# A change to a kernel

A Trainium2 kernel in raw Bass. Each change is traced through the code before it is run; then its result is given, and at the end why.

## The inputs

From the reference program:

~~~python
kernel_name = 'mk_recurrent_d1_jaxref_r8_c84225'
_drawn_inputs = setup_inputs
def setup_inputs(seed: int=0):
    np.random.seed(seed)
    _w = jnp.asarray
    def _L0_attn_setup():
        import jax, jax.numpy as jnp
        import numpy as np
        H = 16
        EPS = 1e-12
        def _l2norm(t):
            n = jnp.sqrt(jnp.sum(t * t, axis=-1, keepdims=True))
            return t / jnp.maximum(n, EPS)
        key = jax.random.key(seed)
        ks = jax.random.split(key, 7)
        B, L, D = (2, 256, 128)
        s = 0.02
        return {'x': jax.random.normal(ks[0], (B, L, D), dtype=jnp.float32), 'Wq': jax.random.normal(ks[1], (D, D), dtype=jnp.float32) * s, 'Wk': jax.random.normal(ks[2], (D, D), dtype=jnp.float32) * s, 'Wv': jax.random.normal(ks[3], (D, D), dtype=jnp.float32) * s, 'Wo': jax.random.normal(ks[4], (D, D), dtype=jnp.float32) * s, 'Wb': jax.random.normal(ks[5], (D, H), dtype=jnp.float32) * s, 'bb': jnp.zeros((H,), dtype=jnp.float32)}
    _L0_attn_in = _L0_attn_setup()
    def _L0_ffn_setup():
        import jax, jax.numpy as jnp
        import numpy as np
        B, S, D, F, E = (8, 128, 128, 512, 8)
        EPS = 1e-05
        key = jax.random.key(seed)
        ks = jax.random.split(key, 4)
        s = 0.02
        return {'input_features': jax.random.normal(ks[0], (B, S, D), jnp.float32), 'centroids': jax.random.normal(ks[1], (E, D), jnp.float32) * 0.1, 'ln_g': jnp.ones((E, D), jnp.float32), 'ln_b': jnp.zeros((E, D), jnp.float32), 'w1': jax.random.normal(ks[2], (E, D, F), jnp.float32) * s, 'b1': jnp.zeros((E, F), jnp.float32), 'w2': jax.random.normal(ks[3], (E, F, D), jnp.float32) * s, 'b2': jnp.zeros((E, D), jnp.float32)}
    _L0_ffn_in = _L0_ffn_setup()
    _d = {'L0_attn_x': _L0_attn_in['x'], 'L0_attn_Wq': _L0_attn_in['Wq'], 'L0_attn_Wk': _L0_attn_in['Wk'], 'L0_attn_Wv': _L0_attn_in['Wv'], 'L0_attn_Wo': _L0_attn_in['Wo'], 'L0_attn_Wb': _L0_attn_in['Wb'], 'L0_attn_bb': _L0_attn_in['bb'], 'L0_ffn_centroids': _L0_ffn_in['centroids'], 'L0_ffn_ln_g': _L0_ffn_in['ln_g'], 'L0_ffn_ln_b': _L0_ffn_in['ln_b'], 'L0_ffn_w1': _L0_ffn_in['w1'], 'L0_ffn_b1': _L0_ffn_in['b1'], 'L0_ffn_w2': _L0_ffn_in['w2'], 'L0_ffn_b2': _L0_ffn_in['b2']}
    _x0 = _d['L0_attn_x']
    _d['L0_attn_x'] = jax.random.normal(jax.random.fold_in(jax.random.key(seed), 1), (8, 512, 128), dtype=_x0.dtype)
    del _x0
    return _d
def setup_inputs(seed=0):
    import zlib
    import numpy as np
    out = dict(_drawn_inputs(seed))
    spreads = {'L0_attn_bb': (0.0, 0.746),
     'L0_ffn_ln_g': (1.0, 0.6),
     'L0_ffn_ln_b': (0.0, 0.8),
     'L0_ffn_b1': (0.0, 0.8),
     'L0_ffn_b2': (0.0, 0.586)}
    factors = {'L0_attn_Wb': 5.661, 'L0_ffn_centroids': 3.4, 'L0_ffn_w1': 6.354, 'L0_ffn_w2': 4.988}
    for name, (base, spread) in spreads.items():
        noise = np.random.default_rng([zlib.crc32(name.encode()), seed]).standard_normal(out[name].shape)
        drawn = base * np.exp(spread * noise) if base else spread * noise
        out[name] = jnp.asarray(drawn.astype(out[name].dtype))
    for name, factor in factors.items():
        out[name] = (out[name] * factor).astype(out[name].dtype)
    return out
~~~

## The kernel

This version passes the check below. Parts that the changes do not touch are left out, as marked.

~~~python
from contextlib import ExitStack
import concourse.bass as bass
from concourse import mybir
F32 = mybir.dt.float32
BF16 = mybir.dt.bfloat16
I32 = mybir.dt.int32
ALU = mybir.AluOpType
ACT = mybir.ActivationFunctionType
AX = mybir.AxisListType
P = 128
D = 128
H, DH = 16, 8
SEQS, SEQ = 8, 512
NT = SEQS * SEQ // P
TPS = SEQ // P
E, F = 8, 512
FC = F // P
TOKENS = NT * P
SLOTS = NT + E - 1
LEAD = 3
ALL = SLOTS + LEAD
KVW = DH * H * DH
BANK = 512
CQ, CK, CV, CB, CA = 0, D, 2 * D, 3 * D, 3 * D + H
PW = CA + E
RX, RALPHA, RSC1, RSH1, RSC2, RSH2, RS = 0, D, D + 1, D + 2, D + 3, D + 4, D + 5
HALF_ROW = RS
RW = 2 * HALF_ROW
LN_EPS = 1e-5
NORM_EPS2 = 1e-24
NOWHERE = 8192.0
RB = 3
RG = 12
EARLY = 6
FIRST = 3
def build(nc, x, wq, wk, wv, wo, wb, bb, cent, ln_g, ln_b, w1, b1, w2, b2, out):
    rows_dram = nc.dram_tensor("token_rows", (TOKENS, RW), F32).ap()
    first_dram = nc.dram_tensor("token_rows_first_units", (TOKENS, HALF_ROW), F32).ap()
# ... lines 39 to 41 left out
    with ctx:
        def sb(name, shape, dt=F32):
            return ctx.enter_context(nc.sbuf_tensor(name, shape, dt))
        def sem(name):
            return ctx.enter_context(nc.semaphore(name))
        row = sb("row", [P, NT, RW])
        proj = sb("proj", [P, NT, PW])
        wcat = sb("wcat", [D, PW])
        wo_sb = sb("wo_sb", [D, D])
        small = sb("small", [3 * E, D])
        gb = sb("gb", [D, 2 * E])
        bb_bc = sb("bb_bc", [P, H])
        w1_sb = sb("w1_sb", [D, E, F])
        w2_sb = sb("w2_sb", [P, E, FC, D])
        b1_bc = sb("b1_bc", [P, E, F])
        b2_bc = sb("b2_bc", [P, E, D])
        col = sb("col", [P, D])
        colhead = sb("colhead", [P, H, DH])
        pidx = sb("pidx", [P, 1])
# ... lines 61 to 68 left out
        ident = sb("ident", [P, P])
        tri = sb("tri", [P, P])
        before = sb("before", [P, P], BF16)
# ... lines 72 to 100 left out
        nothing = sb("nothing", [P, ALL])
# ... lines 102 to 106 left out
        scmp = sb("scmp", [1, ALL, E - 1])
        sexp = sb("sexp", [1, ALL])
        sexp_i = sb("sexp_i", [1, ALL], I32)
        WORK = max(RB * (2 * F + 5 * D), NT * (3 * H + 2 * E + P // 2 + 3 * ALL // 2))
        work = sb("work", [P, WORK])
        used = [0]
        def part(words):
            used[0] += words
            assert used[0] <= WORK
            return work[:, used[0] - words:used[0]]
# ... lines 117 to 127 left out
        rg = proj
        used[0] = 0
        xl, xlT, y, sg, o = (part(RB * D).rearrange("p (r c) -> p r c", r=RB) for _ in range(5))
        h = part(RB * F).rearrange("p (r f) -> p r f", r=RB)
        hT = part(RB * F).rearrange("p (r c t) -> p r c t", r=RB, c=FC)
        xn = proj[:, RG:2 * RG, 0:D]
        u = kv[:, 0, 0:RB * D].rearrange("p (r c) -> p r c", r=RB)
        bank = ctx.enter_context(nc.psum_tensor("bank", [P, 8, BANK], F32))
        prefix = bank[:, 0:4, :].rearrange("p (i a) c -> p i (a c)", i=2)
        small_ps = bank[:, 6, 0:3 * E]
        ranks_ps = bank[:, 6, 0:(NT + 1) * E]
        rank_ps, total_ps = ranks_ps[:, 0:NT * E], ranks_ps[:, NT * E:]
        inv_ps = bank[:, 7, 0:2 * ALL]
        st_ps = bank[:, 4, 0:D]
        qT_ps = bank[:, 5, 0:P]
        aT_ps = bank[:, 6, 0:P]
        s_ps = bank[:, 7, 0:D]
        h_ps = [bank[:, i, :] for i in (0, 1, 2)]
        hT_ps = [bank[:, i, :] for i in (3, 4, 6)]
        xlT_ps = bank[:, 5, 0:P]
        y_ps = bank[:, 7, 0:D]
        names = """w_in small_in bb_in wo_in ffn_in iota_ok const_ok small_T small_ok dv
            st1_ok var1_ok sqrt1_ok scale1_ok xs_ok xs_act_ok st2_ok xT_ps_ok xT_ok pj_ps_ok pj_ok sq_ok
            sum_ok ss_ok ln2_ok logit_ok lnk_ok lnq_ok r2_ok sig_ok mx_ok alpha_ok pl bvs_ok q_scale_ok scalars_ok
            oh_ok rank_ok digits_ok valid_ok oneh_ok apart_ok ohb_ok inv_ok inv_read idx_ok
            bv_ok qn_ok kv_ok pre_ok m_ok red_ok qk_ok qT_ps_ok qT_ok st_ps_ok st_ok aT_ps_ok aT_ok s_ps_ok s_ok rows_x_out rows_out
            xn_ok xl_ok xlT_ps_ok xlT_ok h_ps_ok h_ok hT_ps_ok hT_ok y_ps_ok y1_ok z_ok u_ok sg_ok y2_ok o_ok o_free"""
        S = {n: sem(n) for n in names.split()}
        (w_in, small_in, bb_in, wo_in, ffn_in, iota_ok, const_ok, small_T, small_ok, dv,
         st1_ok, var1_ok, sqrt1_ok, scale1_ok, xs_ok, xs_act_ok, st2_ok, xT_ps_ok, xT_ok, pj_ps_ok, pj_ok, sq_ok,
         sum_ok, ss_ok, ln2_ok, logit_ok, lnk_ok, lnq_ok, r2_ok, sig_ok, mx_ok, alpha_ok, pl, bvs_ok, q_scale_ok, scalars_ok,
         oh_ok, rank_ok, digits_ok, valid_ok, oneh_ok, apart_ok, ohb_ok, inv_ok, inv_read, idx_ok,
         bv_ok, qn_ok, kv_ok, pre_ok, m_ok, red_ok, qk_ok, qT_ps_ok, qT_ok, st_ps_ok, st_ok, aT_ps_ok, aT_ok, s_ps_ok,
         s_ok, rows_x_out, rows_out,
         xn_ok, xl_ok, xlT_ps_ok, xlT_ok, h_ps_ok, h_ok, hT_ps_ok, hT_ok, y_ps_ok, y1_ok, z_ok, u_ok, sg_ok, y2_ok,
         o_ok, o_free) = S.values()
        x_in = [sem(f"x_in{i}") for i in range(SEQS // 2)]
        gath = [sem(f"gath{i}") for i in range(RG)]
        scat = [sem(f"scat{i}") for i in range(RB)]
        def real(s):
            return not isinstance(s, int) or 0 <= s < SLOTS
        def ahead(eng, *values):
            return [v if isinstance(v, int) else eng.snap(v) for v in values]
        def slot_steps(eng, step, keep, ahead_by):
            known = {}
            def expert_of(s, k):
                if k not in known:
                    at = sexp_i[0:1, s:s + 1] if isinstance(s, int) else sexp_i[0:1, bass.ds(s, 1)]
                    known[k] = eng.value_load(at, min_val=0, max_val=E - 1)
                return known[k]
            for s in range(FIRST):
                step(s, s, 0, expert_of)
            carried = {k: eng.alloc_register(f"expert_{k}") for k in range(FIRST - keep, FIRST + ahead_by)}
            for k, reg in carried.items():
                eng.reg_mov(reg, expert_of(k, k))
            with eng.Fori(0, (SLOTS - FIRST) // RG) as it:
                known.clear()
                for k, reg in carried.items():
                    known[k] = eng.snap(reg, min_val=0, max_val=E - 1)
                for k in range(FIRST, FIRST + RG):
                    step(it * RG + k, k, it, expert_of)
                for k, reg in carried.items():
                    eng.reg_mov(reg, expert_of(it * RG + k + RG, k + RG))
            known.clear()
            for k, reg in carried.items():
                known[SLOTS - FIRST + k] = eng.snap(reg, min_val=0, max_val=E - 1)
            for s in range(SLOTS, SLOTS + FIRST):
                step(s, s, 0, expert_of)
# ... lines 196 to 198 left out
        def _(sp):
            for i in range(SEQS // 2):
                two = slice(i * 2 * TPS, (i + 1) * 2 * TPS)
                sp.dma_start(row[:, two, RX:RX + D], xt[:, two, :]).then_inc(x_in[i], 16)
            sp.dma_start(bb_bc[:, :], bb.partition_broadcast(P)).then_inc(bb_in, 16)
            sp.wait_ge(w_in, 64)
            sp.dma_start(wo_sb[:, :], wo).then_inc(wo_in, 16)
            sp.dma_start(w1_sb[:, :, :], w1.rearrange("e d f -> d e f")).then_inc(ffn_in, 16)
            sp.dma_start(w2_sb[:, :, :, :], w2.rearrange("e (c p) d -> p e c d", p=P)).then_inc(ffn_in, 16)
            sp.dma_start(b1_bc[:, :, :], b1.partition_broadcast(P)).then_inc(ffn_in, 16)
            sp.dma_start(b2_bc[:, :, :], b2.partition_broadcast(P)).then_inc(ffn_in, 16)
            sp.wait_ge(alpha_ok, 1)
            sp.wait_ge(scalars_ok, 1)
            sp.dma_start(first_dram.rearrange("(n p) c -> p n c", p=P), row[:, :, 0:RS]).then_inc(rows_x_out, 16)
            with sp.Fori(0, SEQS) as b:
                sp.wait_ge(s_ok, b * TPS + TPS)
                sp.dma_start(rows_dram[bass.ds(b * SEQ, SEQ), :].rearrange("(j p) c -> p j c", p=P),
                             row[:, bass.ds(b * TPS, TPS), :]).then_inc(rows_out, 16)
        @block.gpsimd
        def _(pool):
            g = nc.gpsimd
            def iota(ap, pattern, base=0, per_partition=0):
                return g.iota(ap, pattern, base=base, channel_multiplier=per_partition, allow_small_or_imprecise_dtypes=True)
# ... lines 222 to 228 left out
            iota(tileno[:, :], [[1, NT]])
            iota(slotno[:, :], [[1, ALL]]).then_inc(iota_ok, 1)
            def squares(b, i, width):
                pool.wait_ge(pj_ok, b * TPS + TPS + TPS)
                pool.wait_ge(sum_ok, b + 1)
                p4 = proj[:, bass.ds(b * TPS, TPS), CQ:CQ + width]
                g.tensor_tensor(sq[i][:, :, 0:width], p4, p4, ALU.mult).then_inc(sq_ok, 1)
# ... lines 236 to 250 left out
            def scale_values(b):
                v4 = proj[:, bass.ds(b * TPS, TPS), CV:CV + D].rearrange("p j (h e) -> p j h e", e=DH)
                g.tensor_tensor(v4, v4, rnorm[:, bass.ds(b * TPS, TPS), 1, :].unsqueeze(3).to_broadcast([P, TPS, H, DH]),
                                ALU.mult).then_inc(bv_ok, 1)
            def norm_queries(b):
                q4 = proj[:, bass.ds(b * TPS, TPS), CQ:CQ + D].rearrange("p j (h d) -> p j h d", d=DH)
                g.tensor_tensor(q4, q4, rnorm[:, bass.ds(b * TPS, TPS), 0, :].unsqueeze(3).to_broadcast([P, TPS, H, DH]),
                                ALU.mult).then_inc(qn_ok, 1)
# ... lines 259 to 286 left out
            def gather(s, to, source, index):
                g.indirect_dma_start(rg[:, s % RG, to], None, source[:, :],
                                     bass.IndirectOffsetOnAxis(ap=index[:, s:s + 1], axis=0)).then_inc(gath[s % RG], 16)
            def write(s):
                if s >= 2:
                    pool.wait_ge(scat[(s - 2) % RB], 16 * ((s - 2) // RB) + 16)
                    pool.sem_inc(o_free, 1)
                pool.wait_ge(o_ok, s + 1)
                g.indirect_dma_start(out_rows[:, :], bass.IndirectOffsetOnAxis(ap=sidx[:, s:s + 1], axis=0),
                                     o[:, s % RB, :], None, bounds_check=TOKENS - 1,
                                     oob_is_err=False).then_inc(scat[s % RB], 16)
            for s in range(EARLY):
                gather(s, slice(0, RS), first_dram, gidx)
            pool.wait_ge(rows_out, 16 * SEQS)
            for s in range(EARLY):
                gather(EARLY + s, slice(0, RW), rows_dram, gidx)
                pool.wait_ge(gath[s], 16)
                gather(s, slice(RS, RW), units_dram, uidx)
                if s >= 3:
# ... lines 306 to 313 left out
            for r in range(RB):
                pool.wait_ge(scat[r], 16 * ((SLOTS - r + RB - 1) // RB))
        @block.scalar
        def _(act):
            a = nc.scalar
            act.dma_start(small[0:E, :], cent).then_inc(small_in, 16)
            act.dma_start(small[E:2 * E, :], ln_g).then_inc(small_in, 16)
            act.dma_start(small[2 * E:3 * E, :], ln_b).then_inc(small_in, 16)
            act.dma_start(wcat[:, CQ:CQ + D], wq).then_inc(w_in, 16)
            act.dma_start(wcat[:, CK:CK + D], wk).then_inc(w_in, 16)
            act.dma_start(wcat[:, CV:CV + D], wv).then_inc(w_in, 16)
            act.dma_start(wcat[:, CB:CB + H], wb).then_inc(w_in, 16)
            act.preload_act_table_set("natural_log_exp_and_others")
            act.wait_ge(small_T, 1)
            a.copy(wcat[:, CA:CA + E], small_ps[:, 0:E])
            a.copy(gb[:, :], small_ps[:, E:3 * E]).then_inc(small_ok, 1)
            def rough_scale_1(i):
                n = halves[i]
                act.wait_ge(var1_ok, i + 1)
                a.activation(tmp[:, n], var1[:, n], ACT.Ln).then_inc(sqrt1_ok, 1)
                act.wait_ge(sqrt1_ok, 2 * i + 1)
                a.activation(row[:, n, RSC1], tmp[:, n], ACT.Exp, scale=-0.5).then_inc(sqrt1_ok, 1)
# ... lines 336 to 338 left out
            def xn_of(b, i, j):
                r = row[:, bass.ds(b * TPS + j, 1), :].rearrange("p o c -> p (o c)")
                a.activation(xs[i][:, j, :], r[:, RX:RX + D], ACT.Identity, bias=r[:, RSH1:RSH1 + 1],
                             scale=r[:, RSC1:RSC1 + 1]).then_inc(xs_act_ok, 1)
            def out_xT(c, j):
                act.wait_ge(xT_ps_ok, c)
                a.copy(xT[:, j % 2, :], bank[:, 4 + j % 2, 0:P]).then_inc(xT_ok, 1)
            def sequence(b, i, more_xn, more_xT):
                n = b * TPS
# ... lines 348 to 350 left out
                for j in range(TPS):
# ... lines 352 to 357 left out
                    act.wait_ge(pj_ps_ok, c[j])
                    a.copy(proj[:, bass.ds(n + j, 1), :], bank[:, j:j + 1, 0:PW]).then_inc(pj_ok, 1)
                    if j == 1 and isinstance(b, int) and b == 0:
                        rough_scale_1(1)
# ... lines 362 to 385 left out
            def out_s(n, c, r):
                act.wait_ge(s_ps_ok, c)
                a.copy(row[:, bass.ds(n, 1), RS:RS + D], s_ps.unsqueeze(1)).then_inc(s_ok, 1)
            def out_aT(c, r):
                act.wait_ge(aT_ps_ok, c)
                a.copy(aT[:, r, :], aT_ps).then_inc(aT_ok, 1)
            def stage(n, j):
                a.copy(qk[:, j % 2:j % 2 + 1, :], proj[:, bass.ds(n, 1), CQ:CQ + 2 * D]).then_inc(qk_ok, 1)
            def partition_one_hot(n):
                if not isinstance(n, int) or n:
                    act.wait_ge(ohb_ok, n)
                a.activation(apart, col[:, :], ACT.Square, bias=pb[:, bass.ds(n, 1)], scale=-1.0).then_inc(apart_ok, 1)
                act.wait_ge(apart_ok, n + 1)
                a.activation(ohb[:, bass.ds(n, 1), :].rearrange("p o c -> p (o c)"), apart, ACT.Relu, bias=1.0,
                             scale=-1.0).then_inc(ohb_ok, 1)
            def tiles(b, first, last):
                at = range(0 if first else -1, TPS)
                c = dict(zip(at, ahead(act, *(b * TPS + j for j in at))))
                g = ahead(act, *(b * (TPS - 1) + j for j in range(TPS)))
                for j in range(TPS):
                    n = b * TPS + j
                    if j:
                        act.wait_ge(qT_ps_ok, g[j])
                        a.copy(qT[:, j % 2, :], qT_ps).then_inc(qT_ok, 1)
                    if j >= 2 or not first:
                        out_s(n - 2, c[j - 1], j % 2)
                    if j >= 1 or not first:
                        out_aT(c[j], (j - 1) % 2)
                    if j == 0 and first:
                        act.wait_ge(st_ps_ok, 1)
                    if j < 2 or not last:
                        if j == 2:
                            act.wait_ge(qn_ok, b + 2)
                        stage(n + 2, j)
                    if j == 1 and first:
                        act.wait_ge(valid_ok, 1)
                        a.activation(oha[:, 2, :, :], oha[:, 0, :, :], ACT.Copy, scale=pplus[:, 0:1]).then_inc(oneh_ok, 1)
                    if first and j >= 2:
                        partition_one_hot(j - 2)
                    elif not first and not last:
                        at = 2 + (b - 1) * (TPS + 1) + j + (j > 2)
                        partition_one_hot(at)
                        if j == 2:
                            partition_one_hot(at + 1)
# ... lines 430 to 439 left out
            act.wait_ge(idx_ok, 1)
            def layernorm_1(s, k, rounds):
                r, n = k % RG, rounds + k // RG
                split = r < EARLY and not (isinstance(n, int) and n == 0)
                act.wait_ge(gath[r], n * 16 + 16 + (16 if split else 0))
                rows = rg[:, r, :]
                a.activation(xn[:, r, :], rows[:, RX:RX + D], ACT.Identity, bias=rows[:, RSH1:RSH1 + 1],
                             scale=rows[:, RSC1:RSC1 + 1]).then_inc(xn_ok, 1)
            def layernorm_2(s, k):
                act.wait_ge(xn_ok, s + 1)
                rows = rg[:, k % RG, :]
                a.activation(xl[:, k % RB, :], xn[:, k % RG, :], ACT.Identity, bias=rows[:, RSH2:RSH2 + 1],
                             scale=rows[:, RSC2:RSC2 + 1]).then_inc(xl_ok, 1)
            def gain_and_shift(s, k, e):
                act.wait_ge(xlT_ps_ok, s + 1)
                a.activation(xlT[:, k % RB, :], xlT_ps, ACT.Identity, bias=gb[:, bass.ds(e + E, 1)],
                             scale=gb[:, bass.ds(e, 1)]).then_inc(xlT_ok, 1)
            for s in range(3):
                layernorm_1(s, s, 0)
                if s < 2:
                    layernorm_2(s, s)
            gain_and_shift(0, 0, act.value_load(sexp_i[0:1, 0:1], min_val=0, max_val=E - 1))
            def step(s, k, rounds, expert_of):
                if real(s):
                    layernorm_2(s + 2, k + 2)
                    layernorm_1(s + 3, k + 3, rounds)
                if real(s - 3):
                    act.wait_ge(z_ok, s - 2)
                    a.activation(sg[:, k % RB, :], y[:, k % RB, :], ACT.Sigmoid).then_inc(sg_ok, 1)
                if real(s):
                    gain_and_shift(s + 1, k + 1, expert_of(s + 1, k + 1))
                    expert_of(s + 2, k + 2)
                if real(s - 1):
                    act.wait_ge(hT_ps_ok, s)
                    a.activation(hT[:, (k - 1) % RB, :, :].rearrange("p c t -> p (c t)"), hT_ps[(k - 1) % RB],
                                 ACT.Relu).then_inc(hT_ok, 1)
            slot_steps(act, step, 0, 2)
        @block.tensor
        def _(pe):
            t = nc.tensor
            pe.wait_ge(const_ok, 1)
            pe.wait_ge(small_in, 48)
            t.transpose(small_ps, small[:, :], ident[0:3 * E, 0:3 * E]).then_inc(small_T, 1)
            pe.wait_ge(small_ok, 1)
            pe.wait_ge(w_in, 64)
            def turn_xn(i, j):
                t.transpose(bank[:, 4 + j % 2, 0:P], xs[i][:, j, :], ident[:, :]).then_inc(xT_ps_ok, 1)
            def sequence(b, i, more):
                n = b * TPS
                c = ahead(pe, *(n + j + 1 for j in range(TPS)))
                a2, a3, s2 = ahead(pe, 2 * b + 1, 2 * b + 2, b + 2)
                for j in range(TPS):
# ... lines 492 to 501 left out
                    pe.wait_ge(pj_ok, c[j])
                    t.matmul(bank[:, j, 0:PW], xT[:, j % 2, :], wcat[:, :], start=True, stop=True).then_inc(pj_ps_ok, 1)
            pe.wait_ge(xs_ok, 1)
            turn_xn(0, 0)
# ... lines 506 to 513 left out
            for back in range(1, NT + 1):
                last = t.matmul(ranks_ps[:, back * E:], ones[:, :], oh2[:, 0:(NT + 1 - back) * E], start=False,
                                stop=(back == NT))
            last.then_inc(rank_ok, 1)
            pe.wait_ge(wo_in, 16)
            def turn_output(j, c, g):
                pe.wait_ge(red_ok, c[j + 1])
                if not isinstance(c[j], int) or c[j] > 1:
                    pe.wait_ge(aT_ok, c[j - 1])
                if j % TPS == 0:
                    t.transpose(aT_ps, attn[:, j % 2, :], ident[:, :]).then_inc(aT_ps_ok, 1)
                else:
                    t.matmul(aT_ps, attn[:, j % 2, :], ident[:, :], start=True, stop=False)
                    pe.wait_ge(qT_ok, g[j])
                    pe.wait_ge(st_ok, g[j])
                    t.matmul(aT_ps, state[:, j % TPS - 1, :], qT[:, j % 2, :], start=False, stop=True).then_inc(aT_ps_ok, 1)
            def output_product(j, c):
                pe.wait_ge(aT_ok, c[j])
                if not isinstance(c[j], int) or c[j] > 1:
                    pe.wait_ge(s_ok, c[j - 1])
                t.matmul(s_ps, aT[:, j % 2, :], wo_sb[:, :], start=True, stop=True).then_inc(s_ps_ok, 1)
            def tiles(b, first, last):
                at = range(-2, TPS + 1) if first else range(-3, TPS + 1)
                c = dict(zip(at, ahead(pe, *(b * TPS + j + 1 for j in at))))
                g = {j: s for j, s in zip(range(TPS), ahead(pe, *(b * (TPS - 1) + j for j in range(TPS))))}
                g[-1] = g[0]
                for j in range(TPS):
                    def sums(half):
                        return t.matmul(prefix[:, j % 2, half * BANK:(half + 1) * BANK], tri[:, :],
                                        kv[:, j % 2, half * BANK:(half + 1) * BANK], start=True, stop=True)
                    pe.wait_ge(kv_ok, c[j])
                    if j >= 2 or not first:
                        pe.wait_ge(m_ok, c[j - 2])
                    sums(0)
                    pe.wait_ge(qk_ok, c[j])
                    if j:
                        if j > 1 or not first:
                            pe.wait_ge(qT_ok, g[j - 1])
                        t.transpose(qT_ps, qk[:, j % 2, 0:D], ident[:, :]).then_inc(qT_ps_ok, 1)
                    sums(1).then_inc(pre_ok, 1)
                    if j < TPS - 1:
                        if j or not first:
                            pe.wait_ge(st_ok, g[j])
                        t.matmul(st_ps, qk[:, j % 2, D:2 * D],
                                 proj[:, bass.ds(b * TPS + j, 1), CV:CV + D].rearrange("p o c -> p (o c)"), start=(j == 0),
                                 stop=True, skip_group_check=True).then_inc(st_ps_ok, 1)
                    if j == 0 and last:
                        pe.wait_ge(inv_read, 1)
                    if j >= 2 or not first:
                        output_product(j - 2, c)
                    if j or not first:
                        turn_output(j - 1, c, g)
# ... lines 566 to 571 left out
            for n in range(NT):
                last = t.matmul(inv_ps, ohb[:, n, :], oha[:, 1:3, n, :], start=(n == 0), stop=(n == NT - 1))
            last.then_inc(inv_ok, 1)
            tiles(SEQS - 1, False, True)
            c = {j: (SEQS - 1) * TPS + j + 1 for j in range(TPS + 1)}
            g = {j: (SEQS - 1) * (TPS - 1) + j for j in range(TPS)}
            turn_output(TPS - 1, c, g)
            output_product(TPS - 2, c)
            output_product(TPS - 1, c)
            pe.wait_ge(ffn_in, 64)
            def transpose_x(s, k):
                pe.wait_ge(xl_ok, s + 1)
                t.transpose(xlT_ps, xl[:, k % RB, :], ident[:, :]).then_inc(xlT_ps_ok, 1)
            transpose_x(0, 0)
            def step(s, k, rounds, expert_of):
                if real(s):
                    e = expert_of(s, k)
                    pe.wait_ge(xlT_ok, s + 1)
                    t.matmul(h_ps[k % RB], xlT[:, k % RB, :],
                             w1_sb[:, bass.ds(e, 1), :].rearrange("p o f -> p (o f)"), start=True,
                             stop=True).then_inc(h_ps_ok, 1)
                    if real(s + 1):
                        expert_of(s + 1, k + 1)
                    transpose_x(s + 1, k + 1)
                if real(s - 1):
                    r = (k - 1) % RB
                    pe.wait_ge(h_ok, s)
                    for c in range(FC):
                        last = t.transpose(hT_ps[r][:, c * P:c * P + P], h[:, r, c * P:c * P + P], ident[:, :])
                    last.then_inc(hT_ps_ok, 1)
                if real(s - 2):
                    r = (k - 2) % RB
                    e = expert_of(s - 2, k - 2)
                    pe.wait_ge(hT_ok, s - 1)
                    if real(s - 3):
                        pe.wait_ge(y1_ok, s - 2)
                    for c in range(FC):
                        last = t.matmul(y_ps, hT[:, r, c, :],
                                        w2_sb[:, bass.ds(e, 1), c, :].rearrange("p o d -> p (o d)"),
                                        start=(c == 0), stop=(c == FC - 1))
                    last.then_inc(y_ps_ok, 1)
            slot_steps(pe, step, 2, 1)
        @block.vector
        def _(dve):
            v = nc.vector
            chain = [0]
            def link(ins, meanwhile=None):
                chain[0] += 1
                ins.then_inc(dv, 1)
                if meanwhile:
                    meanwhile()
                dve.wait_ge(dv, chain[0])
            dve.wait_ge(iota_ok, 1)
            v.memset(ones[:, :], 1.0)
            v.memset(row[:, :, RS + D:RW], 0.0)
            v.memset(oh_all[:, NT, :], 0.0)
            for z in pe8:
                v.memset(z[:, :], 0.0)
            link(v.tensor_single_scalar(phead_i[:, :], pidx_i[:, :], 3, ALU.arith_shift_right))
            v.tensor_scalar(tri[:, :], col[:, :], pidx[:, 0:1], None, ALU.is_ge)
            v.tensor_scalar(before[:, :], col[:, :], pidx[:, 0:1], None, ALU.is_gt)
            v.tensor_scalar(ident[:, :], col[:, :], pidx[:, 0:1], None, ALU.is_equal).then_inc(const_ok, 1)
            link(v.tensor_copy(phead[:, :], phead_i[:, :]))
            v.tensor_scalar(same_head[:, :], colhead[:, :, :].rearrange("p h d -> p (h d)"), phead[:, 0:1], None, ALU.is_equal)
            dve.sem_inc(sum_ok, 2)
            def mean_and_variance(st, mean, var, tmp, meanwhile=None):
                v.tensor_tensor(mean, st[:, :, 1], st[:, :, 4], ALU.add)
                v.tensor_tensor(tmp, st[:, :, 1], st[:, :, 4], ALU.subtract)
                link(v.tensor_tensor(var, st[:, :, 2], st[:, :, 5], ALU.add), meanwhile)
                v.tensor_scalar(mean, mean, 0.5, None, ALU.mult)
                v.scalar_tensor_tensor(tmp, tmp, 0.25, tmp, ALU.mult, ALU.mult)
                link(v.tensor_scalar(var, var, 1.0 / D, LN_EPS, ALU.mult, ALU.add), meanwhile)
                return v.tensor_tensor(var, var, tmp, ALU.add)
            def newton(r, a_, t_, meanwhile=None):
                link(v.tensor_tensor(t_, r, r, ALU.mult), meanwhile)
                link(v.scalar_tensor_tensor(t_, t_, -0.5, a_, ALU.mult, ALU.mult), meanwhile)
                return v.scalar_tensor_tensor(r, t_, 1.5, r, ALU.add, ALU.mult)
            taken = [0]
            def statistics_of_x():
                n = taken[0]
                taken[0] += 1
                if n % (2 * TPS) == 0:
                    dve.wait_ge(x_in[n // (2 * TPS)], 16)
                return v.bn_stats(st1[:, n, :], row[:, n, RX:RX + D])
# ... lines 656 to 670 left out
            def xn_of(b, i):
                for j in range(2):
                    r = row[:, bass.ds(b * TPS + j, 1), :].rearrange("p o c -> p (o c)")
                    last = v.tensor_scalar(xs[i][:, j, :], r[:, RX:RX + D], r[:, RSC1:RSC1 + 1], r[:, RSH1:RSH1 + 1],
                                           ALU.mult, ALU.add)
                last.then_inc(xs_ok, 1)
            def statistics(b, i, count, count_act):
                dve.wait_ge(xs_ok, count)
                for j in range(TPS):
                    if j == 2:
                        dve.wait_ge(xs_act_ok, count_act)
                    last = v.bn_stats(st2[:, bass.ds(b * TPS + j, 1), :].rearrange("p o c -> p (o c)"), xs[i][:, j, :])
                last.then_inc(st2_ok, 1)
            def squared_norms(b, i, count):
                dve.wait_ge(sq_ok, count)
                v.tensor_reduce(ss[:, bass.ds(b * TPS, TPS), :, :].rearrange("p j a h -> p j (a h)"),
                                sq[i].rearrange("p j (h d) -> p j h d", d=DH), AX.X, ALU.add).then_inc(sum_ok, 1)
# ... lines 688 to 706 left out
            def clamp(part):
                return v.tensor_scalar(part, part, NORM_EPS2, None, ALU.max)
# ... lines 709 to 715 left out
            def last_sums(half):
                link(v.tensor_reduce(ss[:, NT - TPS:NT, half, :],
                                     sq[1][:, :, half * D:(half + 1) * D].rearrange("p j (h d) -> p j h d", d=DH), AX.X, ALU.add))
                clamp(ss[:, done:NT, half, :]).then_inc(ss_ok, 1)
# ... lines 720 to 727 left out
            def over_tiles(ap):
                return ap.unsqueeze(1).to_broadcast([P, NT, E])
            def over_experts(ap):
                return ap.unsqueeze(2).to_broadcast([P, NT, E])
# ... lines 732 to 767 left out
            def slot_experts():
                link(v.tensor_tensor(scmp[:, :, :], slotno[0:1, :].unsqueeze(2).to_broadcast([1, ALL, E - 1]),
                                     pe8[es][0:1, 4:4 + E - 1].unsqueeze(1).to_broadcast([1, ALL, E - 1]), ALU.is_ge))
                link(v.tensor_reduce(sexp[:, :], scmp[:, :, :], AX.X, ALU.add))
                v.tensor_copy(sexp_i[:, :], sexp[:, :])
            def slot_tokens():
                dve.wait_ge(inv_ok, 1)
                v.tensor_copy(inv[:, :, :].rearrange("p a s -> p (a s)"), inv_ps).then_inc(inv_read, 1)
                dve.wait_ge(inv_read, 1)
                v.scalar_tensor_tensor(tok[:, :], inv[:, 0, :], float(P), inv[:, 1, :], ALU.mult, ALU.add)
                link(v.tensor_scalar(nothing[:, :], inv[:, 1, :], 0.0, None, ALU.is_equal))
                link(v.scalar_tensor_tensor(past[:, :], nothing[:, :], NOWHERE, tok[:, :], ALU.mult, ALU.add))
                v.tensor_scalar(past[:, :], past[:, :], -1.0, None, ALU.add)
                link(v.tensor_tensor(tok[:, :], nothing[:, :], tok[:, :], ALU.add))
                v.tensor_copy(sidx[:, :], past[:, :])
                link(v.tensor_scalar(tok[:, :], tok[:, :], -1.0, None, ALU.add))
                link(v.tensor_copy(gidx[:, :], tok[:, :]))
                link(v.tensor_scalar(tok[:, 0:EARLY], tok[:, 0:EARLY], 2.0, 1.0, ALU.mult, ALU.add))
                v.tensor_copy(uidx[:, :], tok[:, 0:EARLY]).then_inc(idx_ok, 1)
            dve.sem_inc(red_ok, 1)
            dve.wait_ge(qn_ok, 1)
            def tiles(b):
                counts = ahead(dve, *(b * TPS + j + 1 for j in range(TPS)))
                states = ahead(dve, *(b * (TPS - 1) + j + 1 for j in range(TPS - 1)))
                for j in range(TPS):
                    n = b * TPS + j
                    q3 = proj[:, bass.ds(n, 1), CQ:CQ + D].rearrange("p o (h d) -> p (o d) h", d=DH)
                    if j == 0:
                        dve.wait_ge(qn_ok, b + 1)
                    dve.wait_ge(red_ok, counts[j])
                    dve.wait_ge(pre_ok, counts[j])
                    v.tensor_tensor(m[:, :].rearrange("p (d h e) -> p d h e", d=DH, h=H),
                                    prefix[:, j % 2, :].rearrange("p (d h e) -> p d h e", d=DH, h=H),
                                    q3.unsqueeze(3).to_broadcast([P, DH, H, DH]), ALU.mult).then_inc(m_ok, 1)
                    if j < TPS - 1:
                        dve.wait_ge(st_ps_ok, states[j])
                        v.tensor_tensor(state[:, j, :], st_ps, same_head[:, :], ALU.mult).then_inc(st_ok, 1)
                    dve.wait_ge(m_ok, counts[j])
                    v.tensor_reduce(attn[:, j % 2, :], m[:, :].rearrange("p (d c) -> p c d", d=DH), AX.X,
                                    ALU.add).then_inc(red_ok, 1)
            with dve.Fori(0, SEQS - 1) as b:
                tiles(b)
            slot_experts()
            slot_tokens()
            tiles(SEQS - 1)
            dve.wait_ge(ffn_in, 64)
            def step(s, k, rounds, expert_of):
                a, ra, ga = real(s - 3), k % RB, (k - 3) % RG
                if a:
                    e = expert_of(s - 3, k - 3)
                    dve.wait_ge(y_ps_ok, s - 2)
                    v.tensor_tensor(y[:, ra, :], y_ps, b2_bc[:, bass.ds(e, 1), :].rearrange("p o d -> p (o d)"),
                                    ALU.add).then_inc(y1_ok, 1)
                    dve.wait_ge(y1_ok, s - 2)
                    v.scalar_tensor_tensor(y[:, ra, :], y[:, ra, :], rg[:, ga, RALPHA:RALPHA + 1], xn[:, ga, :],
                                           ALU.mult, ALU.add).then_inc(z_ok, 1)
                    dve.wait_ge(z_ok, s - 2)
                    if ga < EARLY:
                        n = rounds if not isinstance(s, int) else (s - 3) // RG
                        dve.wait_ge(gath[ga], n * 16 + 32)
                    v.tensor_tensor(u[:, ra, :], y[:, ra, :], rg[:, ga, RS:RS + D], ALU.mult).then_inc(u_ok, 1)
                if real(s):
                    e = expert_of(s, k)
                    dve.wait_ge(h_ps_ok, s + 1)
                    v.tensor_tensor(h[:, ra, :], h_ps[ra], b1_bc[:, bass.ds(e, 1), :].rearrange("p o f -> p (o f)"),
                                    ALU.add).then_inc(h_ok, 1)
                    if real(s + 1):
                        expert_of(s + 1, k + 1)
                if a:
                    dve.wait_ge(sg_ok, s - 2)
                    dve.wait_ge(u_ok, s - 2)
                    v.tensor_tensor(u[:, ra, :], u[:, ra, :], sg[:, ra, :], ALU.mult).then_inc(y2_ok, 1)
                    dve.wait_ge(y2_ok, s - 2)
                    dve.wait_ge(o_free, s - 2)
                    v.tensor_tensor(o[:, ra, :], u[:, ra, :], rg[:, ga, RX:RX + D], ALU.add).then_inc(o_ok, 1)
            slot_steps(dve, step, 3, 1)
_INS = ["L0_attn_x", "L0_attn_Wq", "L0_attn_Wk", "L0_attn_Wv", "L0_attn_Wo", "L0_attn_Wb", "L0_attn_bb",
        "L0_ffn_centroids", "L0_ffn_ln_g", "L0_ffn_ln_b", "L0_ffn_w1", "L0_ffn_b1", "L0_ffn_w2", "L0_ffn_b2"]
def kernel(**inputs):
    import numpy as _np
    import concourse.bacc as _bacc
    from concourse.bass_utils import run_bass_kernel_spmd as _run
    nc = _bacc.Bacc("TRN2", target_bir_lowering=False, num_devices=1)
    arrays, args = {}, []
    for name in _INS:
        a = _np.ascontiguousarray(inputs[name])
        arrays[f"in_{name}"] = a
        args.append(nc.dram_tensor(f"in_{name}", a.shape, mybir.dt.from_np(a.dtype), kind="ExternalInput").ap())
    args.append(nc.dram_tensor("out_dram", (SEQS, SEQ, D), F32, kind="ExternalOutput").ap())
    build(nc, *args)
    r = _run(nc, [arrays], core_ids=[0])
    return r.results[0]["out_dram"]
~~~

## The check

Each version is built for the chip and then run in the instruction-level simulator with its race detector on. The run must end, and the outputs must be finite and agree with the reference within bounds. A version can fail by a data race, a semaphore race, a deadlock, NaN or inf, wrong values, a read of memory that it has not written, or a refusal by the build. The simulator fills memory that was never written with NaN and refuses most reads of bytes that still belong to an earlier tile.

## Change 1, to the kernel above

~~~diff
--- before.py
+++ after.py
@@ -48,13 +48,15 @@
         proj = sb("proj", [P, NT, PW])
         wcat = sb("wcat", [D, PW])
         wo_sb = sb("wo_sb", [D, D])
-        small = sb("small", [3 * E, D])
+        small = sb("small", [(3 + FC) * E, D])
         gb = sb("gb", [D, 2 * E])
         bb_bc = sb("bb_bc", [P, H])
         w1_sb = sb("w1_sb", [D, E, F])
         w2_sb = sb("w2_sb", [P, E, FC, D])
-        b1_bc = sb("b1_bc", [P, E, F])
-        b2_bc = sb("b2_bc", [P, E, D])
+        b1_sb = sb("b1_sb", [P, E, FC])
+        b2_sb = sb("b2_sb", [1, E, D])
+        w1s = [sb(f"w1s{i}", [D, F]) for i in range(2)]
+        ones_row = sb("ones_row", [1, P])
         col = sb("col", [P, D])
         colhead = sb("colhead", [P, H, DH])
         pidx = sb("pidx", [P, 1])
@@ -107,7 +109,7 @@
         scmp = sb("scmp", [1, ALL, E - 1])
         sexp = sb("sexp", [1, ALL])
         sexp_i = sb("sexp_i", [1, ALL], I32)
-        WORK = max(RB * (2 * F + 5 * D), NT * (3 * H + 2 * E + P // 2 + 3 * ALL // 2))
+        WORK = max(RB * (F + 5 * D), NT * (3 * H + 2 * E + P // 2 + 3 * ALL // 2))
         work = sb("work", [P, WORK])
         used = [0]
         def part(words):
@@ -128,13 +130,12 @@
         rg = proj
         used[0] = 0
         xl, xlT, y, sg, o = (part(RB * D).rearrange("p (r c) -> p r c", r=RB) for _ in range(5))
-        h = part(RB * F).rearrange("p (r f) -> p r f", r=RB)
         hT = part(RB * F).rearrange("p (r c t) -> p r c t", r=RB, c=FC)
         xn = proj[:, RG:2 * RG, 0:D]
         u = kv[:, 0, 0:RB * D].rearrange("p (r c) -> p r c", r=RB)
         bank = ctx.enter_context(nc.psum_tensor("bank", [P, 8, BANK], F32))
         prefix = bank[:, 0:4, :].rearrange("p (i a) c -> p i (a c)", i=2)
-        small_ps = bank[:, 6, 0:3 * E]
+        small_ps = bank[:, 6, 0:(3 + FC) * E]
         ranks_ps = bank[:, 6, 0:(NT + 1) * E]
         rank_ps, total_ps = ranks_ps[:, 0:NT * E], ranks_ps[:, NT * E:]
         inv_ps = bank[:, 7, 0:2 * ALL]
@@ -142,16 +143,15 @@
         qT_ps = bank[:, 5, 0:P]
         aT_ps = bank[:, 6, 0:P]
         s_ps = bank[:, 7, 0:D]
-        h_ps = [bank[:, i, :] for i in (0, 1, 2)]
-        hT_ps = [bank[:, i, :] for i in (3, 4, 6)]
+        hT_ps = [bank[:, i, :] for i in (0, 1)]
         xlT_ps = bank[:, 5, 0:P]
-        y_ps = bank[:, 7, 0:D]
+        y_ps = [bank[:, i, 0:D] for i in (6, 7)]
         names = """w_in small_in bb_in wo_in ffn_in iota_ok const_ok small_T small_ok dv
             st1_ok var1_ok sqrt1_ok scale1_ok xs_ok xs_act_ok st2_ok xT_ps_ok xT_ok pj_ps_ok pj_ok sq_ok
             sum_ok ss_ok ln2_ok logit_ok lnk_ok lnq_ok r2_ok sig_ok mx_ok alpha_ok pl bvs_ok q_scale_ok scalars_ok
             oh_ok rank_ok digits_ok valid_ok oneh_ok apart_ok ohb_ok inv_ok inv_read idx_ok
             bv_ok qn_ok kv_ok pre_ok m_ok red_ok qk_ok qT_ps_ok qT_ok st_ps_ok st_ok aT_ps_ok aT_ok s_ps_ok s_ok rows_x_out rows_out
-            xn_ok xl_ok xlT_ps_ok xlT_ok h_ps_ok h_ok hT_ps_ok hT_ok y_ps_ok y1_ok z_ok u_ok sg_ok y2_ok o_ok o_free"""
+            xn_ok xl_ok xlT_ps_ok xlT_ok w1_ok hT_ps_ok b1_ok hT_ok y_ps_ok z_ok u_ok sg_ok y2_ok o_ok o_free"""
         S = {n: sem(n) for n in names.split()}
         (w_in, small_in, bb_in, wo_in, ffn_in, iota_ok, const_ok, small_T, small_ok, dv,
          st1_ok, var1_ok, sqrt1_ok, scale1_ok, xs_ok, xs_act_ok, st2_ok, xT_ps_ok, xT_ok, pj_ps_ok, pj_ok, sq_ok,
@@ -159,7 +159,7 @@
          oh_ok, rank_ok, digits_ok, valid_ok, oneh_ok, apart_ok, ohb_ok, inv_ok, inv_read, idx_ok,
          bv_ok, qn_ok, kv_ok, pre_ok, m_ok, red_ok, qk_ok, qT_ps_ok, qT_ok, st_ps_ok, st_ok, aT_ps_ok, aT_ok, s_ps_ok,
          s_ok, rows_x_out, rows_out,
-         xn_ok, xl_ok, xlT_ps_ok, xlT_ok, h_ps_ok, h_ok, hT_ps_ok, hT_ok, y_ps_ok, y1_ok, z_ok, u_ok, sg_ok, y2_ok,
+         xn_ok, xl_ok, xlT_ps_ok, xlT_ok, w1_ok, hT_ps_ok, b1_ok, hT_ok, y_ps_ok, z_ok, u_ok, sg_ok, y2_ok,
          o_ok, o_free) = S.values()
         x_in = [sem(f"x_in{i}") for i in range(SEQS // 2)]
         gath = [sem(f"gath{i}") for i in range(RG)]
@@ -205,8 +205,7 @@
             sp.dma_start(wo_sb[:, :], wo).then_inc(wo_in, 16)
             sp.dma_start(w1_sb[:, :, :], w1.rearrange("e d f -> d e f")).then_inc(ffn_in, 16)
             sp.dma_start(w2_sb[:, :, :, :], w2.rearrange("e (c p) d -> p e c d", p=P)).then_inc(ffn_in, 16)
-            sp.dma_start(b1_bc[:, :, :], b1.partition_broadcast(P)).then_inc(ffn_in, 16)
-            sp.dma_start(b2_bc[:, :, :], b2.partition_broadcast(P)).then_inc(ffn_in, 16)
+            sp.dma_start(b2_sb[:, :, :], b2.unsqueeze(0)).then_inc(ffn_in, 16)
             sp.wait_ge(alpha_ok, 1)
             sp.wait_ge(scalars_ok, 1)
             sp.dma_start(first_dram.rearrange("(n p) c -> p n c", p=P), row[:, :, 0:RS]).then_inc(rows_x_out, 16)
@@ -319,6 +318,7 @@
             act.dma_start(small[0:E, :], cent).then_inc(small_in, 16)
             act.dma_start(small[E:2 * E, :], ln_g).then_inc(small_in, 16)
             act.dma_start(small[2 * E:3 * E, :], ln_b).then_inc(small_in, 16)
+            act.dma_start(small[3 * E:, :], b1.rearrange("e (c p) -> (e c) p", p=P)).then_inc(small_in, 16)
             act.dma_start(wcat[:, CQ:CQ + D], wq).then_inc(w_in, 16)
             act.dma_start(wcat[:, CK:CK + D], wk).then_inc(w_in, 16)
             act.dma_start(wcat[:, CV:CV + D], wv).then_inc(w_in, 16)
@@ -326,7 +326,8 @@
             act.preload_act_table_set("natural_log_exp_and_others")
             act.wait_ge(small_T, 1)
             a.copy(wcat[:, CA:CA + E], small_ps[:, 0:E])
-            a.copy(gb[:, :], small_ps[:, E:3 * E]).then_inc(small_ok, 1)
+            a.copy(gb[:, :], small_ps[:, E:3 * E])
+            a.copy(b1_sb[:, :, :].rearrange("p e c -> p (e c)"), small_ps[:, 3 * E:]).then_inc(small_ok, 1)
             def rough_scale_1(i):
                 n = halves[i]
                 act.wait_ge(var1_ok, i + 1)
@@ -460,26 +461,25 @@
                     layernorm_2(s, s)
             gain_and_shift(0, 0, act.value_load(sexp_i[0:1, 0:1], min_val=0, max_val=E - 1))
             def step(s, k, rounds, expert_of):
+                if real(s - 1):
+                    act.wait_ge(b1_ok, s)
+                    a.activation(hT[:, (k - 1) % RB, :, :], hT[:, (k - 1) % RB, :, :], ACT.Relu).then_inc(hT_ok, 1)
                 if real(s):
                     layernorm_2(s + 2, k + 2)
-                    layernorm_1(s + 3, k + 3, rounds)
-                if real(s - 3):
-                    act.wait_ge(z_ok, s - 2)
-                    a.activation(sg[:, k % RB, :], y[:, k % RB, :], ACT.Sigmoid).then_inc(sg_ok, 1)
+                if real(s - 2):
+                    act.wait_ge(z_ok, s - 1)
+                    a.activation(sg[:, (k - 2) % RB, :], y[:, (k - 2) % RB, :], ACT.Sigmoid).then_inc(sg_ok, 1)
                 if real(s):
                     gain_and_shift(s + 1, k + 1, expert_of(s + 1, k + 1))
                     expert_of(s + 2, k + 2)
-                if real(s - 1):
-                    act.wait_ge(hT_ps_ok, s)
-                    a.activation(hT[:, (k - 1) % RB, :, :].rearrange("p c t -> p (c t)"), hT_ps[(k - 1) % RB],
-                                 ACT.Relu).then_inc(hT_ok, 1)
+                    layernorm_1(s + 3, k + 3, rounds)
             slot_steps(act, step, 0, 2)
         @block.tensor
         def _(pe):
             t = nc.tensor
             pe.wait_ge(const_ok, 1)
-            pe.wait_ge(small_in, 48)
-            t.transpose(small_ps, small[:, :], ident[0:3 * E, 0:3 * E]).then_inc(small_T, 1)
+            pe.wait_ge(small_in, 64)
+            t.transpose(small_ps, small[:, :], ident[0:(3 + FC) * E, 0:(3 + FC) * E]).then_inc(small_T, 1)
             pe.wait_ge(small_ok, 1)
             pe.wait_ge(w_in, 64)
             def turn_xn(i, j):
@@ -578,39 +578,33 @@
             turn_output(TPS - 1, c, g)
             output_product(TPS - 2, c)
             output_product(TPS - 1, c)
-            pe.wait_ge(ffn_in, 64)
+            pe.wait_ge(ffn_in, 48)
             def transpose_x(s, k):
                 pe.wait_ge(xl_ok, s + 1)
                 t.transpose(xlT_ps, xl[:, k % RB, :], ident[:, :]).then_inc(xlT_ps_ok, 1)
             transpose_x(0, 0)
             def step(s, k, rounds, expert_of):
                 if real(s):
-                    e = expert_of(s, k)
                     pe.wait_ge(xlT_ok, s + 1)
-                    t.matmul(h_ps[k % RB], xlT[:, k % RB, :],
-                             w1_sb[:, bass.ds(e, 1), :].rearrange("p o f -> p (o f)"), start=True,
-                             stop=True).then_inc(h_ps_ok, 1)
-                    if real(s + 1):
-                        expert_of(s + 1, k + 1)
+                    pe.wait_ge(w1_ok, s + 1)
+                    for c in range(FC):
+                        last = t.matmul(hT_ps[k % 2][:, c * P:(c + 1) * P], w1s[k % 2][:, c * P:(c + 1) * P],
+                                        xlT[:, k % RB, :], start=True, stop=True)
+                    last.then_inc(hT_ps_ok, 1)
                     transpose_x(s + 1, k + 1)
                 if real(s - 1):
-                    r = (k - 1) % RB
-                    pe.wait_ge(h_ok, s)
+                    e = expert_of(s - 1, k - 1)
+                    t.matmul(y_ps[(k - 1) % 2], ones_row[:, :], b2_sb[:, bass.ds(e, 1), :].rearrange("p o d -> p (o d)"),
+                             start=True, stop=False)
+                    pe.wait_ge(hT_ok, s)
                     for c in range(FC):
-                        last = t.transpose(hT_ps[r][:, c * P:c * P + P], h[:, r, c * P:c * P + P], ident[:, :])
-                    last.then_inc(hT_ps_ok, 1)
-                if real(s - 2):
-                    r = (k - 2) % RB
-                    e = expert_of(s - 2, k - 2)
-                    pe.wait_ge(hT_ok, s - 1)
-                    if real(s - 3):
-                        pe.wait_ge(y1_ok, s - 2)
-                    for c in range(FC):
-                        last = t.matmul(y_ps, hT[:, r, c, :],
+                        last = t.matmul(y_ps[(k - 1) % 2], hT[:, (k - 1) % RB, c, :],
                                         w2_sb[:, bass.ds(e, 1), c, :].rearrange("p o d -> p (o d)"),
-                                        start=(c == 0), stop=(c == FC - 1))
+                                        start=False, stop=(c == FC - 1))
                     last.then_inc(y_ps_ok, 1)
-            slot_steps(pe, step, 2, 1)
+                if real(s):
+                    expert_of(s, k)
+            slot_steps(pe, step, 1, 0)
         @block.vector
         def _(dve):
             v = nc.vector
@@ -623,6 +617,7 @@
                 dve.wait_ge(dv, chain[0])
             dve.wait_ge(iota_ok, 1)
             v.memset(ones[:, :], 1.0)
+            v.memset(ones_row[:, :], 1.0)
             v.memset(row[:, :, RS + D:RW], 0.0)
             v.memset(oh_all[:, NT, :], 0.0)
             for z in pe8:
@@ -810,37 +805,40 @@
             slot_experts()
             slot_tokens()
             tiles(SEQS - 1)
-            dve.wait_ge(ffn_in, 64)
+            dve.wait_ge(ffn_in, 48)
+            def take_w1(s, k, e):
+                v.tensor_copy(w1s[k % 2][:, :], w1_sb[:, bass.ds(e, 1), :].rearrange("p o f -> p (o f)")).then_inc(w1_ok, 1)
+            take_w1(0, 0, dve.value_load(sexp_i[0:1, 0:1], min_val=0, max_val=E - 1))
             def step(s, k, rounds, expert_of):
-                a, ra, ga = real(s - 3), k % RB, (k - 3) % RG
-                if a:
-                    e = expert_of(s - 3, k - 3)
-                    dve.wait_ge(y_ps_ok, s - 2)
-                    v.tensor_tensor(y[:, ra, :], y_ps, b2_bc[:, bass.ds(e, 1), :].rearrange("p o d -> p (o d)"),
-                                    ALU.add).then_inc(y1_ok, 1)
-                    dve.wait_ge(y1_ok, s - 2)
-                    v.scalar_tensor_tensor(y[:, ra, :], y[:, ra, :], rg[:, ga, RALPHA:RALPHA + 1], xn[:, ga, :],
+                done, r, ga = real(s - 2), (k - 2) % RB, (k - 2) % RG
+                if real(s):
+                    expert_of(s + 1, k + 1)
+                if done:
+                    dve.wait_ge(y_ps_ok, s - 1)
+                    v.scalar_tensor_tensor(y[:, r, :], y_ps[(k - 2) % 2], rg[:, ga, RALPHA:RALPHA + 1], xn[:, ga, :],
                                            ALU.mult, ALU.add).then_inc(z_ok, 1)
-                    dve.wait_ge(z_ok, s - 2)
+                if real(s):
+                    take_w1(s + 1, k + 1, expert_of(s + 1, k + 1))
+                if done:
+                    dve.wait_ge(z_ok, s - 1)
                     if ga < EARLY:
-                        n = rounds if not isinstance(s, int) else (s - 3) // RG
-                        dve.wait_ge(gath[ga], n * 16 + 32)
-                    v.tensor_tensor(u[:, ra, :], y[:, ra, :], rg[:, ga, RS:RS + D], ALU.mult).then_inc(u_ok, 1)
+                        dve.wait_ge(gath[ga], (rounds + (k - 2) // RG) * 16 + 32)
+                    v.tensor_tensor(u[:, r, :], y[:, r, :], rg[:, ga, RS:RS + D], ALU.mult).then_inc(u_ok, 1)
                 if real(s):
                     e = expert_of(s, k)
-                    dve.wait_ge(h_ps_ok, s + 1)
-                    v.tensor_tensor(h[:, ra, :], h_ps[ra], b1_bc[:, bass.ds(e, 1), :].rearrange("p o f -> p (o f)"),
-                                    ALU.add).then_inc(h_ok, 1)
-                    if real(s + 1):
-                        expert_of(s + 1, k + 1)
-                if a:
-                    dve.wait_ge(sg_ok, s - 2)
-                    dve.wait_ge(u_ok, s - 2)
-                    v.tensor_tensor(u[:, ra, :], u[:, ra, :], sg[:, ra, :], ALU.mult).then_inc(y2_ok, 1)
-                    dve.wait_ge(y2_ok, s - 2)
-                    dve.wait_ge(o_free, s - 2)
-                    v.tensor_tensor(o[:, ra, :], u[:, ra, :], rg[:, ga, RX:RX + D], ALU.add).then_inc(o_ok, 1)
-            slot_steps(dve, step, 3, 1)
+                    dve.wait_ge(hT_ps_ok, s + 1)
+                    v.tensor_tensor(hT[:, k % RB, :, :], hT_ps[k % 2].rearrange("p (c t) -> p c t", c=FC),
+                                    b1_sb[:, bass.ds(e, 1), :].rearrange("p o c -> p (o c)").unsqueeze(2).to_broadcast([P, FC, P]),
+                                    ALU.add).then_inc(b1_ok, 1)
+                    expert_of(s + 2, k + 2)
+                if done:
+                    dve.wait_ge(sg_ok, s - 1)
+                    dve.wait_ge(u_ok, s - 1)
+                    v.tensor_tensor(u[:, r, :], u[:, r, :], sg[:, r, :], ALU.mult).then_inc(y2_ok, 1)
+                    dve.wait_ge(y2_ok, s - 1)
+                    dve.wait_ge(o_free, s - 1)
+                    v.tensor_tensor(o[:, r, :], u[:, r, :], rg[:, ga, RX:RX + D], ALU.add).then_inc(o_ok, 1)
+            slot_steps(dve, step, 0, 2)
 _INS = ["L0_attn_x", "L0_attn_Wq", "L0_attn_Wk", "L0_attn_Wv", "L0_attn_Wo", "L0_attn_Wb", "L0_attn_bb",
         "L0_ffn_centroids", "L0_ffn_ln_g", "L0_ffn_ln_b", "L0_ffn_w1", "L0_ffn_b1", "L0_ffn_w2", "L0_ffn_b2"]
 def kernel(**inputs):
~~~

### Trace

1. The diff, in order.
- SBUF: `small` grows to 56 rows; `b1_bc`, `b2_bc` become `b1_sb`, `b2_sb`; `w1s[2]` and `ones_row` are new; `h` goes, so `hT` moves inside `work`.
- PSUM: `small_ps` covers 56 columns of bank 6; `hT_ps` is banks 0, 1; `y_ps` is banks 6, 7; `h_ps` goes.
- Semaphores: `h_ps_ok`, `h_ok`, `y1_ok` go; `w1_ok`, `b1_ok` arrive.
- DMA: `ffn_in` totals 48, `small_in` 64.
- ACT: an extra copy into `b1_sb`; the Relu moves first in the step and works in place; the sigmoid is for slot s-2; `layernorm_1` moves last.
- PE: four matmuls give hT directly; the bias product opens the y group one slot earlier; `slot_steps(pe, step, 1, 0)`.
- DVE: a memset of `ones_row`, `take_w1`, the b1 add, the tail at s-2; `slot_steps(dve, step, 0, 2)`.

2. Setup counts and layout. The w1, w2 and b2 loads give 48, and both PE and DVE wait for 48. Four loads on `small_in` give 64, which PE waits for. `small[3*E:]` holds rows (e c), so its transpose holds column e*4+c with f inside the chunk on partitions, matching `b1_sb[p, e, c]`. The transpose is [56,128] to [128,56] with a 56x56 identity, 224 bytes of bank 6. `small_ok` now sits on the last of the three copies. Consistent.

3. Space. Removed: 16384 + 4096 bytes per partition. Added: 4096 for `w1s`, 4096 for `b2_sb`, 512 for `ones_row`, 128 for `b1_sb`. `WORK` stays 32*191 = 6112 words. SBUF use shrinks.

4. Values. `hT_ps` chunk c is `w1s` chunk transposed times `xlT`, giving [f, token]. DVE adds b1 per partition and chunk, ACT applies Relu, and y accumulates `ones_row`ᵀ times b2 (K=1) plus four chunks. The bias has start=True and the rest start=False in a bank no other open group shares. Each hT chunk is a complete group, so a later clear of the written bits in its bank loses nothing. Every DVE instruction has at most one PSUM input.

5. Expert registers. PE carries k=2: trip end uses `expert_of(.., 14)`, and the tail names it 38, which step 39 reads as s-1. DVE carries 3 and 4; k=14 reads 15, 14 and 16, all known for the moves. The last read is column 40 of 42. Good.

6. Is `w1s[(s+1)%2]` overwritten while PE still reads it for slot s-1? `take_w1(s+1)` is in DVE step s; step s-1 waited `dve.wait_ge(hT_ps_ok, s + 1)`, there `hT_ps_ok` >= s, which is matmul s-1 complete. That closes it. Parity holds, because 12 is even.

7. `hT_ps[s%2]`: PE step s overwrites slot s-2, read by the b1 add of DVE step s-2. PE step s-1 waited `hT_ok` >= s-1, whose Relu waited `b1_ok` >= s-1. Ordered.

8. `hT[k%RB]`: the b1 add of slot s replaces slot s-3; DVE step s first waited `y_ps_ok` >= s-1, so y of s-3 is finished. `xl` slot s+2 replaces s-1, and ACT waited `b1_ok` >= s, behind PE's transpose and matmul of s-1. `xlT` slot s+1 replaces s-2, covered by the same wait.

9. The `gath` count: slot 12 at k=14, it=0 needs 1*16+32 = 48; slot 37 at s=39 has 37//12 = 3, so 80 = 32 + 3*16. Right. `layernorm_2(s+2)` needs `xn_ok` s+3, given at the end of ACT step s-1. No wait cycle shows: ACT step s needs DVE step s-1's b1 add, which needs PE step s-1, which needs ACT step s-2.

10. First uses of banks 6 and 7. `y_ps[0]` first at step 1: `output_product(TPS - 1, c)` waited for the last `aT_ok`. `y_ps[1]` at step 2: PE has waited for `xlT_ok`, issued on ACT after the last `out_s`, and the Trainium skill states that ScalarE is strict FIFO. Fine.

11. `y_ps` reuse in the steady state. PE step s writes slot s-1 into bank 6 or 7 over slot s-3, read by the `scalar_tensor_tensor` of DVE step s-1 (`z_ok` = s-2). The removed `pe.wait_ge(y1_ok, s - 2)` used to guard y. What guards the bias matmul now, as it comes before `pe.wait_ge(hT_ok, s)`? In the same step PE waits `xlT_ok` >= s+1. That comes from `gain_and_shift(s)` in ACT step s-1, behind `act.wait_ge(z_ok, (s-1)-1)` = s-2. For s=3: `xlT_ok` >= 4 comes after `z_ok` >= 1, so bank 6 is free of slot 0. For s=20 likewise: `z_ok` >= 18. `w1_ok` >= s+1 gives the same order on DVE.

12. Does that hold at the end? Both guarding waits are inside `if real(s):`. At s=39, `real(39)` is false while `real(38)` is true. So step 39 begins with `t.matmul(y_ps[(k - 1) % 2], ones_row...)`, slot 38, into `y_ps[0]`, bank 6, with no wait before it. The previous tenant is slot 36, read in DVE step 38, giving `z_ok` = 37.

13. What PE holds by then, from step 38: `xlT_ok` >= 39 (ACT step 37, after `z_ok` >= 36, slot 35); `w1_ok` >= 39 (`take_w1(38)`, DVE step 37, behind slot 35's read); `xl_ok` >= 40 (`layernorm_2(39)`, ACT step 37, before that step's sigmoid); `hT_ok` >= 38 (Relu of slot 37, after `b1_ok` >= 38, from DVE step 37). None reaches DVE step 38. The wait `hT_ok` >= 39 that follows the bias would not help either way for the bias itself.

14. The other direction: DVE step 38 waits `y_ps_ok` >= 37, set at PE step 37, then reads bank 6. PE may meanwhile run step 38 and the bias of step 39. The tail of DVE step 37, with waits on `sg_ok` and `o_free`, stands before that read, so PE can really get ahead. Write and read of bank 6, columns 0:128, are unordered: a WAR race and a possible bank collision. Step 40 issues nothing on PE, so slot 38 is the only case.

15. Weighing. Registers, layouts, counts, `w1s`, `hT` and `hT_ps` reuse all close on explicit waits. The one open place is the drained last slot: the bias matmul of slot 38 against DVE's read of slot 36's y in bank 6, because the waits that protected it incidentally are skipped once `real(s)` is false. The lack of an ordering edge does not depend on the schedule, so a race detector should report it; wrong values would need the unlucky timing. Forecast: a data race on PSUM.

Verdict before the run: it fails with a data race (chance of passing: 8 in 100).

### Result

The version failed with a data race.

~~~text
PsumBankConflict: PSUM bank conflict (core 0): PE WRITE(bank) and the earlier DVE READ(bank) both use PSUM bank 6, partitions 0-31, and nothing orders them: the earlier instruction is DVE instruction #488 and engine PE is only synchronized with DVE instructions through #485.
Prior Instruction I-4260 : DVE TensorScalarPtr wait:S[y_ps_ok]>=R[DVE_tmp_4159] out=[dt.float32@work_set+768:[[6112, 128], [1, 128]]] in=[dt.float32@bank_set+3072:[[4096, 128], [1, 128]], dt.float32@proj_set+128:[[13056, 128], [1, 1]], dt.float32@proj_set+4896:[[13056, 128], [1, 128]]] op0=AluOpType.mult reverse0=False op1=AluOpType.add reverse1=False apply_transpose=False is_tensor_scalar_addr=False is_scalar_tensor_tensor=True is_tensor_tensor_scan=False negate_second_output=False  update:S[z_ok]++1
Current Instruction I-3120 :  PE Matmult out=[dt.float32@bank_set+3072:[[4096, 128], [1, 128]]] in=[dt.float32@b2_sb_set:R[PE_tmp_3118][[1024, 1], [1, 128]], dt.float32@ones_row_set:[[128, 1], [1, 128]]] start_tensor_calc=True stop_tensor_calc=False tile_size=(32, 128) tile_position=(0, 0) 
~~~

## Trying a fix

Steps 12 to 14 found it. DVE #488 reads bank 6 (offset 3072) with `proj_set+4896`, row 12, so slot 36; PE's `ones_row` matmul for slot 38 holds DVE only through #485. The bias matmul needs its own wait on slot s-3's `z_ok`.

~~~diff
--- before.py
+++ after.py
@@ -595,4 +595,6 @@
                 if real(s - 1):
                     e = expert_of(s - 1, k - 1)
+                    if real(s - 3):
+                        pe.wait_ge(z_ok, s - 2)
                     t.matmul(y_ps[(k - 1) % 2], ones_row[:, :], b2_sb[:, bass.ds(e, 1), :].rearrange("p o d -> p (o d)"),
                              start=True, stop=False)
~~~

Slot s-3 raises `z_ok` to s-2, so step 39 now waits for 37, which is slot 36's read. Steps 3 to 38 already implied that order, and the read needs only `y_ps_ok` from PE step s-2, so no cycle arises. Steps 1 and 2 skip the wait. The count totals 39, above every value waited for. Remaining risk: a fault the race hid, such as the K=1 matmul opening the group or the expert registers; both look sound. Chance of passing: 90 in 100.

The patched version passed the check.

The pass bears out the missing order; the patched version was not run on a chip. The wait cures the fault and gives up only slot 38's early bias product. Three remarks need correcting. "row 12, so slot 36": row 12 fits slots 12 and 24 too; the missing order picks 36. "needs only `y_ps_ok`": DVE's earlier waits, `o_free` among them, also precede the read. "above every value waited for": DVE waits for 39 at s = 40, equal to the total.

## Why change 1 failed

TensorE may write a PSUM bank again only after a wait that implies the last read of that bank in the quadrants it writes, in the drain steps as well. Before the change, `pe.wait_ge(y1_ok, s - 2)` stood under `if real(s - 3):`, directly before the y product, so it held in the drain steps too.

A run on a chip could go wrong too: the Trainium skill's page on PSUM says that a TensorE write overlapping a VectorE read in one bank and quadrant raises an error and spoils the data read.

The trace in hindsight. Steps 12 to 14 decided it, and they hold. Step 13's `hT_ok` >= 38 fits the message's limit of #485, which is likely the b1 add of DVE step 37. Step 10's claim about the last `out_s` rests partly on left-out ACT lines. The patched version's pass settles, for the simulator, the doubts on counts, registers, `w1s`, `hT` and `hT_ps`.

To carry over. When a change removes a PSUM buffer's own wait and relies on another wait that happens to imply it, check the drain steps of the pipeline, where a condition such as `if real(s):` skips that other wait while the write still runs.
